# A change to a kernel

A Trainium2 kernel in raw Bass. Each change is traced through the code before it is run; then its result is given, and at the end why.

## The inputs

From the reference program:

~~~python
kernel_name = 'mk_xattn_ffn_d4_seqx_r8_94c0ba'
~~~

The reference program's inputs, by name, type and shape:

~~~text
x: float32 [32, 64, 128]
ctx_1024: float32 [32, 64, 128]
L0_xattn_ln1_g: float32 [128]
L0_xattn_ln1_b: float32 [128]
L0_xattn_ln2_g: float32 [128]
L0_xattn_ln2_b: float32 [128]
L0_xattn_Wq: float32 [128, 1024]
L0_xattn_Wkv: float32 [128, 2048]
L0_xattn_Wo: float32 [1024, 128]
L0_ffn_ln_gamma: float32 [128]
L0_ffn_ln_beta: float32 [128]
L0_ffn_fc1_q: int32 [128, 512]
L0_ffn_fc1_scales: float32 [1, 512]
L0_ffn_fc1_bias: float32 [512]
L0_ffn_fc2_q: int32 [512, 128]
L0_ffn_fc2_scales: float32 [4, 128]
L0_ffn_fc2_bias: float32 [128]
L1_xattn_Wq: float32 [128, 128]
L1_xattn_bq: float32 [128]
L1_xattn_Wk: float32 [128, 128]
L1_xattn_bk: float32 [128]
L1_xattn_Wv: float32 [128, 128]
L1_xattn_bv: float32 [128]
L1_xattn_Wo: float32 [128, 128]
L1_xattn_bo: float32 [128]
L1_ffn_w_r1: float32 [128, 32]
L1_ffn_b_r1: float32 [32]
L1_ffn_w_r2: float32 [32, 8]
L1_ffn_b_r2: float32 [8]
L1_ffn_w_h1: float32 [128, 32]
L1_ffn_b_h1: float32 [32]
L1_ffn_w_h2: float32 [32, 1]
L1_ffn_b_h2: float32 [1]
L1_ffn_expert_w1: float32 [8, 256, 64]
L1_ffn_expert_b1: float32 [8, 64]
L1_ffn_expert_w2: float32 [8, 64, 384]
L1_ffn_expert_b2: float32 [8, 384]
L1_ffn_w_s1: float32 [256, 64]
L1_ffn_b_s1: float32 [64]
L1_ffn_w_s2: float32 [64, 384]
L1_ffn_b_s2: float32 [384]
L1_ffn_shared_weight: float32 []
L1_ffn_w_f1: float32 [128, 256]
L1_ffn_b_f1: float32 [256]
L1_ffn_w_f2: float32 [256, 128]
L1_ffn_b_f2: float32 [128]
L1_ffn_integration_weight: float32 [128]
L1_ffn_mu: float32 [128]
L2_xattn_Wq: float32 [128, 128]
L2_xattn_bq: float32 [128]
L2_xattn_Wk: float32 [128, 128]
L2_xattn_bk: float32 [128]
L2_xattn_Wv: float32 [128, 128]
L2_xattn_bv: float32 [128]
L2_xattn_Wo: float32 [128, 128]
L2_xattn_bo: float32 [128]
L2_ffn_W_in: float32 [128, 512]
L2_ffn_b_in: float32 [512]
L2_ffn_W_out: float32 [512, 128]
L2_ffn_b_out: float32 [128]
L3_xattn_Wq: float32 [128, 128]
L3_xattn_bq: float32 [128]
L3_xattn_Wk: float32 [128, 128]
L3_xattn_bk: float32 [128]
L3_xattn_Wv: float32 [128, 128]
L3_xattn_bv: float32 [128]
L3_xattn_Wo: float32 [128, 128]
L3_xattn_bo: float32 [128]
L3_ffn_gate_w: float32 [8, 128]
L3_ffn_weight: float32 [8, 128, 128]
~~~

## The kernel

This version passes the check below. Parts that the changes do not touch are left out, as marked.

~~~python
from contextlib import ExitStack
import numpy as np
import concourse.bass as bass
from concourse import mybir
F32 = mybir.dt.float32
BF16 = mybir.dt.bfloat16
I32 = mybir.dt.int32
U32 = mybir.dt.uint32
ALU = mybir.AluOpType
ACT = mybir.ActivationFunctionType
AX = mybir.AxisListType
B, S, D = 32, 64, 128
P = 128
TILES = B * S // P
BANKS = 8
# ... lines 16 to 23 left out
E, HE = 8, 64
EC = E * HE // P
C1 = 512
MAGIC = 12582912.0
class At:
    def __init__(self, n, pair=None):
        self.n, self.pair = n, pair
    def __sub__(self, k):
        return At(self.n - k, self.pair)
    def times(self, a, b=0):
        v = a * self.n + b
        return v if self.pair is None else self.pair * (2 * a) + v
    def valid(self, tiles):
        return 0 <= self.n < tiles
class Banks:
    def __init__(self):
        self.count = [0] * BANKS
    def plan(self, order, tiles, last):
        fills = Fills({job: b if isinstance(b, tuple) else (b, b) for job, b, _ in order})
        for step in range(tiles + last):
            for job, _, lag in order:
                if 0 <= step - lag < tiles:
                    k = fills.banks[job][(step - lag) % 2]
                    fills.at[job, step - lag] = self.count[k]
                    self.count[k] += 1
        fills.per_pair = [sum((b[0] == k) + (b[1] == k) for b in fills.banks.values()) for k in range(BANKS)]
# ... lines 50 to 57 stand in the diff
        return fills
class Fills:
    def __init__(self, banks):
        self.at, self.banks, self.per_pair = {}, banks, None
    def bank(self, job, t):
        b = self.banks[job]
        return b[t.n] if isinstance(b, dict) else b[t.n % 2]
    def before(self, job, t, more=0):
        v = self.at[job, t.n] + more
        return v if t.pair is None else t.pair * self.per_pair[self.bank(job, t)] + v
def run_steps(engine, tiles, last, body):
    for n in range(tiles + last):
        body(At(n))
# ... lines 71 to 97 left out
def build(nc, A, out, stop=99):
    banks = Banks()
    ctx = ExitStack()
    with ctx:
# ... lines 102 to 123 left out
        def col(table, at, name, i=0, n=1):
# ... lines 125 to 164 left out
        used = {"n": 0}
        def carve(n, start=None, dt=None):
            if start is not None:
                used["n"] = start
            a = arena[:, used["n"]:used["n"] + n]
            used["n"] += n
            assert used["n"] <= ARENA, used
            return a
# ... lines 173 to 179 left out
        full = [sem(f"bank_full{k}") for k in range(BANKS)]
        free = [sem(f"bank_free{k}") for k in range(BANKS)]
        def fill(pe, plan, job, t):
            pe.wait_ge(free[plan.bank(job, t)], plan.before(job, t, 1))
        def filled(eng, plan, job, t):
            eng.wait_ge(full[plan.bank(job, t)], plan.before(job, t, 1))
        def stored(eng, plan, job, t):
            eng.wait_ge(free[plan.bank(job, t)], plan.before(job, t, 2))
        pe_parts, act_parts, dve_parts, pool_parts, sp_parts = [], [], [], [], []
# ... lines 189 to 201 left out
        def sp_load_be2(sp):
            sp.wait_ge(zeroed, 1)
            for q in range(3):
                for n in range(2):
                    sp.dma_start(be2[32 * q + E * n:32 * q + E * (n + 1), n, :], A["b_e2"]).then_inc(loaded_be2, 16)
            sel = A["const"][0:E, slice(CONST["sel"][0], CONST["sel"][0] + EC * P)].rearrange("e (c h k) -> e c h k", c=EC, h=2)
            masks = sel32.rearrange("e (m h k) -> e m h k", m=len(MASKS), h=2)
            for n in range(2):
                for h in range(2):
                    sp.dma_start(masks[E * n:E * (n + 1), n:6:2, h, :], sel[:, 1 - h:EC - h, h, :]).then_inc(loaded_sel, 16)
                sp.dma_start(masks[E * n:E * (n + 1), 6, n, :], sel[:, n * (EC - 1), n, :]).then_inc(loaded_sel, 16)
# ... lines 213 to 215 left out
        def sp_load_w1f(sp):
            def put(name, src, rows=slice(0, P), a=0, width=None):
                s0, s1 = W1S[name][0], W1F[src][0]
                n = width or W1F[src][1]
                sp.dma_start(w1f[rows, s0 + a:s0 + a + n], A["w1f"][0:rows.stop - rows.start, s1:s1 + n]).then_inc(loaded_w1f, 16)
            x0 = W1S["e1x"][0]
            to = w1f[:, x0:x0 + 1024].rearrange("p (w c h k) -> p w c h k", w=2, c=EC, h=2)
            s0 = W1F["e1x"][0]
# ... lines 224 to 260 left out
        f1_derived_ready = sem("f1_derived_ready")
# ... lines 262 to 328 left out
        def dve_setup2(dve):
# ... lines 330 to 341 left out
            nc.vector.tensor_scalar(dv("sw"), dv("tanh"), 0.5, 0.5, ALU.mult, ALU.add).then_inc(f1_derived_ready, 1)
# ... lines 343 to 353 left out
            m.then_inc(f1_derived_ready, 1)
# ... lines 355 to 358 left out
        class Norm:
            def __init__(self, name, i):
                self.i, self.tiles = i, 0
                self.stats_done, self.var_done, self.eps_added, self.rstd_done, self.y_ready = (
                    sem(f"{name}_{x}") for x in ("stats", "var", "eps", "rstd", "y"))
# ... lines 364 to 366 left out
            def stats(self, dve, src, t, base):
                u, n = t.n % 2, t.times(1, base + 1)
                carry(dve, "dve")
                nc.vector.bn_stats(st[:, u, self.i, :], src).then_inc(self.stats_done, 1)
                dve.wait_ge(self.stats_done, n)
                carry(dve, "dve")
                nc.vector.bn_aggr(mv[:, u, self.i, :], st[:, u, self.i, :]).then_inc(self.var_done, 1)
            def root(self, pool, t, base):
                u, n = t.n % 2, t.times(1, base + 1)
                pool.wait_ge(self.var_done, n)
                pool.tensor_tensor(ve[:, u, self.i:self.i + 1], mv[:, u, self.i, 1:2], epsv[:, 0:1], ALU.add) \
                    .then_inc(self.eps_added, 1)
                pool.wait_ge(self.eps_added, n)
                pool.tensor_tensor(rstd[:, u, self.i:self.i + 1], ve[:, u, self.i:self.i + 1], epsv[:, 1:2], ALU.pow) \
                    .then_inc(self.rstd_done, 1)
            def apply(self, dve, src, t, base):
                u, n = t.n % 2, t.times(1, base + 1)
                dve.wait_ge(self.rstd_done, n)
                nc.vector.tensor_scalar(yln[:, u, self.i, :], src, mv[:, u, self.i, 0:1], rstd[:, u, self.i:self.i + 1],
                                        ALU.subtract, ALU.mult).then_inc(self.y_ready, 1)
# ... lines 387 to 395 left out
        def cols(table, t, n=P):
            return table[:, t.n * n:(t.n + 1) * n] if t.pair is None else table[:, bass.ds(t.times(n), n)]
        def xt(t):
            return cols(x_tok, t)
        class Tail:
# ... lines 401 to 410 left out
            def add(self, dve, t, job="out", scale=None, stats=True):
# ... lines 412 to 416 left out
                if scale is None:
                    nc.vector.tensor_tensor(xt(t), xt(t), ps(k, P), ALU.add).then_inc(free[k], 1)
# ... lines 419 to 423 left out
            def stats(self, dve, t, job="out"):
                stored(dve, self.plan, job, t)
                self.norm.stats(dve, xt(t), t, self.base)
            def root(self, pool, t):
                self.norm.root(pool, t, self.base)
            def turned(self, dve, t):
# ... lines 430 to 432 left out
                elif t.pair is not None:
                    dve.wait_ge(full[k], self.plan.before(self.job, t, 1 - self.plan.per_pair[k]))
            def apply(self, dve, t):
                if not self.double:
                    self.turned(dve, t)
                self.norm.apply(dve, xt(t), t, self.base)
            def add_bias(self, pool, t):
                n = len(self.bias)
                if n:
                    pool.wait_ge(self.norm.y_ready, t.times(1, self.base + 1))
                for k, b in enumerate(self.bias):
                    b = yln[:, t.n % 2, self.norm.i, :] if isinstance(b, str) else b
                    if k:
                        pool.wait_ge(self.bias_added, t.times(n, k))
                    carry(pool, "pool")
                    pool.tensor_tensor(xt(t), xt(t), b, ALU.add).then_inc(self.bias_added, 1)
            def stats2(self, dve, t):
                dve.wait_ge(self.norm.y_ready, t.times(1, self.base + 1))
# ... lines 451 to 456 left out
            def turn(self, pe, t):
                norm, base = (normB, self.base2) if self.double else (self.norm, self.base)
                k = self.plan.bank(self.job, t)
                fill(pe, self.plan, self.job, t)
                pe.wait_ge(norm.y_ready, t.times(1, base + 1))
                nc.tensor.transpose(ps(k, P), yln[:, t.n % 2, norm.i, :], ident).then_inc(full[k], 1)
            def store(self, act, t):
                k = self.plan.bank(self.job, t)
                filled(act, self.plan, self.job, t)
                if self.affine:
                    m = nc.scalar.activation(cols(lnT, t), ps(k, P), ACT.Identity, bias=vec(self.affine + "_b"),
                                             scale=vec(self.affine + "_g"))
                else:
                    m = nc.scalar.activation(cols(lnT, t), ps(k, P), ACT.Copy)
                m.then_inc(free[k], 1)
                if self.ready is not None:
                    stored(act, self.plan, self.job, t)
                    act.sem_inc(self.ready, 1)
        def lnT_of(eng, tail, t):
            if tail.ready is not None:
                eng.wait_ge(tail.ready, t.times(1, 1))
# ... lines 478 to 580 left out
        def a0_act(act, step):
# ... lines 582 to 605 left out
            if t.valid(TILES):
                u, k = t.n % 2, a0.bank("lat", t)
                filled(act, a0, "lat", t)
                nc.scalar.activation(kvT[:, u, :, 0:S], ps(k, P).rearrange("p (b k) -> p b k", b=2), ACT.Identity,
                                     bias=vec("ln1_b"), scale=vec("ln1_g"))
                nc.scalar.activation(kvT[:, u, :, S:P], ps(k, P, P).rearrange("p (b k) -> p b k", b=2), ACT.Identity,
                                     bias=vec("ln2_b"), scale=vec("ln2_g")).then_inc(free[k], 1)
# ... lines 613 to 640 left out
        def a0_dve(dve, step):
# ... lines 642 to 644 left out
            if t.valid(TILES):
                for b in range(2):
                    filled(dve, a0, f"s{b}a", t)
                    filled(dve, a0, f"s{b}b", t)
                    nc.vector.tensor_reduce(negmax0[:, b, :], psum[:, 2 * b:2 * b + 2, :].rearrange("p a (g k) -> p (a g) k", g=4),
                                            AX.X, ALU.max, negate=True).then_inc(a0_max, 1)
# ... lines 651 to 818 left out
        a1_ctile, a1_max, a1_exp, a1_rsum, a1_probs = (
            sem(f"a1_{x}") for x in ("ctile", "max", "exp", "rsum", "probs"))
# ... lines 821 to 868 left out
        def a1_act(act, step):
# ... lines 870 to 876 left out
            if t.valid(TILES):
# ... lines 878 to 882 left out
                nc.scalar.activation(qk1[:, u, 1, :], ps(k, P, P), ACT.Identity, bias=vec("a1_bk")).then_inc(free[k], 1)
# ... lines 884 to 891 left out
        def a1_dve(dve, step):
# ... lines 893 to 898 left out
            if t.valid(TILES):
                u, k = t.n % 2, a1.bank("s", t)
                filled(dve, a1, "s", t)
                nc.vector.tensor_reduce(sm1[:, u, 0:1], ps(k, P), AX.X, ALU.max, negate=True).then_inc(a1_max, 1)
# ... lines 903 to 943 left out
        TC = C1 // P
        N1 = B * S // C1
        SRC = ("s", "A", "B")
        ITER = range(2)
        ALPHA, BETA, GATE = range(3)
        SIDE = {"A": slice(0, HE), "B": slice(HE, P)}
        def turns():
            return [((0, 0), None, 1, None), ((1, 0), (0, 0), None, None), ((0, 1), (1, 0), None, None), ((1, 1), (0, 1), 2, None),
                    ((2, 0), (1, 1), 3, 0), ((3, 0), (2, 0), None, 1), ((2, 1), (3, 0), None, None), ((3, 1), (2, 1), None, None)]
        def pe_turn(new, old, routed, ended):
# ... lines 954 to 957 left out
            first = [] if new[0] or new[1] else [("R", 0, 0, None)]
            order = first + (at("O") if new[1] == 0 and new[0] else []) + at("H", 0) + at("H", 1)
# ... lines 960 to 975 left out
        def act_turn(new, old, routed, ended):
            def at(kind, arg=None):
                return [(kind, *new, arg)]
            def of(kind):
                return [(kind, *old, None)] if old else []
            first = [] if new[0] or new[1] else [("R", 0, 0, None)]
            order = first + (at("O") if new[1] == 0 and new[0] else []) + at("H", 0) + at("H", 1) + at("H", 2) + at("H", 3) + at("H", "s")
            order = order[:-2] + [("K", 0, 0, None)] + order[-2:] + [("R", 1, 0, None)] + at("O") + [("K", 1, 0, None)] if first else order
            order += of("F") + ([("R", routed, 0, None)] if routed and not first else []) + at("C", BETA)
            routing = [("K", routed, 0, None)] if routed and not first else []
            if new[1] == 0:
                order += of("ha") + at("D") + at("W") + routing + at("C", GATE)
            else:
                order += at("D") + routing + at("C", GATE) + of("ha") + at("C", ALPHA)
            return order
        def dve_turn(new, old, routed, ended):
            def at(kind, arg=None):
                return [(kind, *new, arg)]
            def of(kind):
                return [(kind, *old, None)] if old else []
            first = [] if new[0] or new[1] else [("L", 0, 0, None), ("K", 0, 0, None)]
            order = first
            for m in MASKS:
                order = order + at("M", m)
            if old and old[1] == 0:
                order += of("V")
            order += [("L", 1, 0, None), ("K", 1, 0, None)] if first else []
            order += at("err") + at("clamp") + ([("L", routed, 0, None)] if routed and not first else [])
            routing = [("K", routed, 0, None)] if routed and not first else []
            if new[1] == 0:
                order += of("G") + ([("Z", ended, 1, None)] if ended is not None else []) + at("S") + routing + at("U") + at("E")
# ... lines 1007 to 1016 stand in the diff
                return [f"h{it}{arg}"]
            if kind == "M":
                return [f"m{it}{arg}"]
            if kind == "B":
                return [f"c{it}A{arg}", f"c{it}B{arg}"]
            if kind == "X":
                return [f"c{it}s{p}" for p in shared_parts(it, arg)]
            return {"R": ["rh"], "L": ["lg"], "O": ["oh"], "W": ["cwA", "cwB"], "Z": ["xo"], "F": [f"hh{it}", f"f1{it}0", f"f1{it}1"],
# ... lines 1025 to 1034 stand in the diff
        f1_Hm = carve(2 * len(MASKS) * C1).rearrange("p (n k t) -> p n k t", n=2, k=len(MASKS))
        f1_bb = carve(2 * 3 * C1).rearrange("p (n s t) -> p n s t", n=2, s=3)
        f1_Hs = w0[:, 0:2 * C1].rearrange("p (n t) -> p n t", n=2)
        f1_cw = w0[:, 2 * C1:8 * C1].rearrange("p (n s t) -> p n s t", n=2, s=3)
        f1_tg = f1_H[:, :, 0:3, :]
        f1_ta = [sclA[:, 0:12, :].rearrange("p h d -> p (h d)").rearrange("p (s t) -> p s t", s=3),
                 prjB[:, 0:12, :].rearrange("p h d -> p (h d)").rearrange("p (s t) -> p s t", s=3)]
        f1_N = [sclA[:, 12:16, :].rearrange("p h d -> p (h d)"),
                prjB[:, 12:16, :].rearrange("p h d -> p (h d)")]
        f1_lg = sb("f1_lg", [P, 2, TC, E])
# ... lines 1045 to 1055 left out
        def s1(name):
# ... lines 1057 to 1062 left out
        def tiles_ready(eng, tail, t):
            eng.wait_ge(free[tail.plan.banks["lnt"][0]], t.times(TC, tail.plan.at["lnt", 0] + TC + 1))
        def w1(name, a=0, b=None, rows_=slice(0, P)):
            s0, n = W1S[name]
            return w1f[rows_, s0 + a:s0 + (n if b is None else b)]
        def f1_pe(pe, x):
            kind, c, it, arg = x
            t, n = At(c), c % 2
            X = lnT[:, c * C1:(c + 1) * C1]
# ... lines 1072 to 1074 left out
            if kind == "R":
                tiles_ready(pe, tail_a1, t)
                k = start("rh")
                nc.tensor.matmul(ps(k), w1("rh"), X, start=True, stop=True).then_inc(full[k], 1)
# ... lines 1079 to 1105 left out
            if kind == "M":
# ... lines 1107 to 1109 left out
                nc.tensor.matmul(ps(k), selb[:, MASKS.index(arg), :], f1_ohT[:, n, :], start=True, stop=True).then_inc(full[k], 1)
# ... lines 1111 to 1119 left out
            if kind == "X":
# ... lines 1121 to 1127 left out
                for s, p in zip("AB", shared_parts(it, arg)):
                    k, r = start(f"c{it}s{p}"), SIDE[s]
                    nc.tensor.matmul(ps(k), w1("s2", p * D, (p + 1) * D, r), f1_Hs[r, n, :], start=True, stop=True).then_inc(full[k], 1)
# ... lines 1131 to 1136 left out
                    nc.tensor.matmul(ps(k), w1("f1", j * P, (j + 1) * P), f1_N[n], start=True, stop=True).then_inc(full[k], 1)
# ... lines 1138 to 1153 left out
        def f1_act(act, x):
            kind, c, it, arg = x
# ... lines 1156 to 1159 left out
            if kind == "R":
                k = take("rh")
                nc.scalar.activation(f1_rb[:, n, :], psum[0:32, k, :], ACT.Gelu, bias=vec("b_r1")[0:32, :]).then_inc(free[k], 1)
# ... lines 1163 to 1165 left out
            if kind == "O":
                k = take("oh")
                nc.scalar.activation(f1_ohT[:, n, :], psum[0:96, k, :].bitcast(BF16)[:, 0:C1], ACT.Copy).then_inc(free[k], 1)
# ... lines 1169 to 1172 left out
            if kind == "H":
                k = take(f"h{it}{arg}")
                o, b = (f1_Hs[:, n, :], col(v1f, VECS, "b_s1")) if arg == "s" else (f1_H[:, n, arg, :], be1[:, arg:arg + 1])
                nc.scalar.activation(o, ps(k), ACT.Gelu, bias=b).then_inc(free[k], 1)
            if kind == "C":
                jobs = [("A", arg), ("B", arg)] + [("s", p) for p in shared_parts(it, arg)]
                for s, p in jobs:
# ... lines 1180 to 1183 left out
                    else:
                        o = f1_tg[:, n, i, :] if p == GATE else f1_ta[n][:, i, :]
                        bias = (dv("hbg") if p == GATE else dv("hba")) if s == "s" else 0.0
                        m = nc.scalar.activation(o, ps(k), ACT.Tanh, bias=bias, scale=0.5)
                    m.then_inc(free[k], 1)
            if kind == "D":
                act.preload_act_table_set("natural_log_exp_and_others")
                act.wait_ge(f1_clamped[n], nth(c, 2, it + 1))
                nc.scalar.activation(f1_lb[:, n, :, :], f1_lb[:, n, :, :], ACT.Exp).then_inc(f1_exped[n], 1)
                act.wait_ge(f1_exped[n], nth(c, 2, it + 1))
                nc.scalar.activation(f1_lb[:, n, :, :], f1_lb[:, n, :, :], ACT.Ln, bias=1.0).then_inc(f1_log[n], 1)
                act.preload_act_table(ACT.Gelu)
            if kind == "F":
                k, r = take(f"hh{it}"), SIDE["B"]
                nc.scalar.activation(f1_bb[r, n, 0, :], psum[r, k, :], ACT.Gelu, bias=col(v1f, VECS, "b_h1")[r, :]).then_inc(free[k], 1)
                for j in range(2):
                    k = take(f"f1{it}{j}")
                    nc.scalar.activation(f1_bb[:, n, 1 + j, :], ps(k), ACT.Gelu, bias=vec("b_f1", j)).then_inc(free[k], 1)
            if kind == "ha":
# ... lines 1203 to 1205 left out
                nc.scalar.activation(f1_lb[:, n, 0, :], ps(k), ACT.Tanh, bias=dv("hbh2"), scale=0.5).then_inc(free[k], 1)
        def f1_dve(dve, x, chain):
            kind, c, it, arg = x
            t, n = At(c), c % 2
            X = lnT[:, c * C1:(c + 1) * C1]
# ... lines 1211 to 1255 left out
            if kind == "M":
# ... lines 1257 to 1259 left out
                nc.vector.tensor_tensor(f1_Hm[:, n, MASKS.index(arg), :], f1_H[:, n, j, :], ps(k), ALU.mult).then_inc(free[k], 1)
# ... lines 1261 to 1280 left out
            if kind == "E":
                o, err = (lb, f1_N[n]) if it else (tg, f1_V[:, n, :])
# ... lines 1283 to 1306 left out
            if kind == "G":
# ... lines 1308 to 1312 left out
                stored(dve, f1, f"f2{it}", t)
                stored(dve, f1, f"ha{it}", t)
                link(nc.vector.scalar_tensor_tensor(out=lb[:, 1, :], in0=lb[:, 0, :], scalar=1.0, in1=lb[:, 1, :], op0=ALU.add, op1=ALU.mult))
                nc.vector.tensor_tensor(X, X, lb[:, 1, :], ALU.add).then_inc(f1_x[n], 1)
            if kind == "Z":
                k = f1.bank("xo", t)
                filled(dve, f1, "xo", t)
                nc.vector.tensor_tensor(cols(x_tok, t, C1), cols(x_tok, t, C1), ps(k), ALU.add).then_inc(free[k], 1)
        def f1_dve_setup(dve):
            dve.wait_ge(f1_derived_ready, 1)
# ... lines 1323 to 1343 stand in the diff
        pe_parts.append(f1_pe_run)
        act_parts.append(f1_act_run)
        dve_parts.append(f1_dve_run)
        def f1_over(eng):
            for c in range(N1 - 2, N1):
                stored(eng, f1, "xo", At(c))
        def sp_load_later(sp):
            f1_over(sp)
            for name, dst, src in LATER:
# ... lines 1353 to 1387 stand in the diff
                        fill(pe, a, f"s{i}", t)
                        for b in range(2):
                            nc.tensor.matmul(psum[b * S:(b + 1) * S, a.bank(f"s{i}", t), 0:QUAD * S], identb[r, r], m23b[r, n - 2, 0:QUAD * S],
                                             start=True, stop=False)
                    stored(pe, a, "qk", t)
                    pe.wait_ge(spread, t.times(1, 1))
                    for i in range(4):
                        r, k = slice(i * 32, (i + 1) * 32), a.bank(f"s{i}", t)
                        for b in range(2):
# ... lines 1397 to 1407 stand in the diff
                        for r in range(2):
                            w = wgt(n, "v").rearrange("p (g q c) -> p g q c", q=2, c=DH2)[:, :, r, :]
# ... lines 1410 to 1423 stand in the diff
                        fill(pe, a, f"t{i}", t)
                        for j in range(4):
# ... lines 1426 to 1439 stand in the diff
                    for i in range(2):
                        stored(pe, a, f"t{i}", t)
                    for g in range(HALF):
                        for b in range(2):
# ... lines 1444 to 1451 stand in the diff
                    fill(pe, a, "qk", t)
# ... lines 1453 to 1467 stand in the diff
                        act.wait_ge(a_built, 2 * (n - 1))
                    if t.n >= 2:
                        filled(act, a, "av", t - 2)
                    for r in range(2):
                        rows_ = slice(r * S, (r + 1) * S)
# ... lines 1473 to 1526 stand in the diff
                    dve.wait_ge(maxed, t.times(1, 1))
                    for i in range(4):
# ... lines 1529 to 1544 stand in the diff
                    dve.wait_ge(inverted, t.times(1, 1))
# ... lines 1546 to 1559 stand in the diff
                        pool.wait_ge(a_half, 2 * (n - 1))
                    if t.n >= 2:
# ... lines 1562 to 1583 stand in the diff
                dve.wait_ge(a_half, 2 * (n - 1) - 1)
# ... lines 1585 to 1597 stand in the diff
        used["n"] = 0
        hid2 = carve(FC * B * S).rearrange("p (c t) -> p c t", c=FC)
        hq2 = carve(2 * FC * P).rearrange("p (u c t) -> p u c t", u=2, c=FC)
        hr2 = carve(2 * FC * P).rearrange("p (u c t) -> p u c t", u=2, c=FC)
        win2 = carve(F0)
        win2t, wout2 = (mat(w2f, W2F, name).rearrange("p (c k) -> p c k", c=FC) for name in ("in", "out"))
        small, n_small = pack([("win_inv", FC), ("win_scale", FC), ("wout_inv", FC), ("wout_scale", FC), ("gelu", FC),
                               ("x_max", 1), ("x_all", 1), ("x_scale", 1), ("x_inv", 1),
                               ("h_maxes", FC * CHUNKS), ("h_max", 1), ("h_all", 1), ("h_scale", 1), ("h_inv", 1)])
        small2 = sb("small2", [P, n_small])
        def sm(name, i=0, n=None):
            s0, w = small[name]
# ... lines 1610 to 1643 left out
        def f2_dve_first(dve):
            def link(m):
                f2_link(dve, m)
            def top(name, plan, job, done):
                k = plan.bank(job, T0)
                filled(dve, plan, job, T0)
                nc.vector.tensor_reduce(sm(name)[0:1, :], psum[0:1, k, 0:P], AX.X, ALU.max).then_inc(done, 1)
                dve.wait_ge(done, 1)
# ... lines 1652 to 1661 left out
            nc.vector.tensor_reduce(sm("x_max"), lnT[:, :], AX.X, ALU.max, apply_absolute_value=True).then_inc(f2_xmax, 1)
# ... lines 1663 to 1680 left out
            nc.vector.tensor_reduce(sm("h_max"), sm("h_maxes"), AX.X, ALU.max).then_inc(f2_hmax, 1)
# ... lines 1682 to 1684 left out
        def f2_pe_first(pe):
            def all_largest(name, plan, own, top, job, job_all):
                pe.wait_ge(own, 1)
# ... lines 1688 to 1700 left out
            for i in range(CHUNKS):
                pe.wait_ge(f2_xq, i + 1)
                for c in range(FC):
                    k = f2h.bank(f"h{i}{c}", T0)
                    fill(pe, f2h, f"h{i}{c}", T0)
                    nc.tensor.matmul(ps(k), win2[:, c * P:(c + 1) * P], lnT[:, i * C1:(i + 1) * C1], start=True, stop=True).then_inc(full[k], 1)
# ... lines 1707 to 1731 left out
        def f2_act(act, step):
            t = step
            if t.valid(TILES):
# ... lines 1735 to 1738 left out
                nc.scalar.activation(hr2[:, t.n % 2, :, :], h, ACT.Identity, bias=MAGIC, scale=sm("h_scale")).then_inc(f2_rounded, 1)
# ... lines 1740 to 1787 left out
        f3_step, f3_gap, f3_exp, f3_weights, f3_pair, f3_y, f3_chain, f3_added = (
            sem(f"f3_{x}") for x in ("step", "gap", "exp", "weights", "pair", "y", "chain", "added"))
# ... lines 1790 to 1807 left out
        def f3_act(act):
            def exps(g):
                act.wait_ge(f3_gap, g + 1)
                nc.scalar.activation(ex3[:, slice(*G3[g])], gap3[:, slice(*G3[g])], ACT.Exp).then_inc(f3_exp, 1)
# ... lines 1812 to 1823 left out
        def f3_dve(dve):
# ... lines 1825 to 1829 left out
            def weights(g):
# ... lines 1831 to 1834 left out
                nc.vector.tensor_copy(lg3[:, r, :], ps(k, n_ * E, a * E)).then_inc(free[k], 1)
# ... lines 1836 to 1872 left out
        def f3_pool(pool):
            for n in range(TILES):
# ... lines 1875 to 1882 left out
                pool.tensor_tensor(xt(At(n)), sum3[:, u, :], y3[:, u, :], ALU.add).then_inc(f3_added, 1)
# ... lines 1884 to 1950 left out
    x0, a1, f1, a2, a3 = "L0_xattn_", "L1_xattn_", "L1_ffn_", "L2_xattn_", "L3_xattn_"
# ... lines 1952 to 1994 left out
~~~

## The check

Each version is built for the chip and then run in the instruction-level simulator with its race detector on. The run must end, and the outputs must be finite and agree with the reference within bounds. A version can fail by a data race, a semaphore race, a deadlock, NaN or inf, wrong values, a read of memory that it has not written, or a refusal by the build. The simulator fills memory that was never written with NaN and refuses most reads of bytes that still belong to an earlier tile.

## Change 1, to the kernel above

~~~diff
--- before.py
+++ after.py
@@ -50,8 +50,7 @@
         return fills
     def plan_jobs(self, jobs):
         fills = Fills({})
-        for i, (job, n) in enumerate(jobs):
-            k = i % BANKS
+        for job, n, k in jobs:
             fills.banks.setdefault(job, {})[n] = k
             fills.at[job, n] = self.count[k]
             self.count[k] += 1
@@ -1007,10 +1006,36 @@
             else:
                 order += at("S") + routing + of("G") + at("U") + at("E") + at("P")
             return order
-        def finish(engine):
-            a, b = N1 - 2, N1 - 1
-            return {"pe": [("Z", a, 1, None), ("F", b, 1, None), ("ha", b, 1, None), ("G", b, 1, None), ("Z", b, 1, None)],
-                    "act": [("F", b, 1, None), ("ha", b, 1, None)], "dve": [("Z", a, 1, None), ("G", b, 1, None), ("Z", b, 1, None)]}[engine]
+        LAST, PREV = N1 - 1, N1 - 2
+        def of_last(kind, arg=None):
+            return (kind, LAST, 1, arg)
+        def of_prev(kind):
+            return (kind, PREV, 1, None)
+        PE_END = [of_last("B", BETA), of_last("X", BETA), of_last("B", GATE), of_last("X", GATE), ("lnt0", 0), ("lnt0", 1),
+                  of_last("B", ALPHA), of_last("X", ALPHA), of_prev("ha"), of_prev("G"), ("qk", 0), ("qk", 1), ("s", 0), ("v", 0),
+                  of_last("F"), ("v", 1), ("lnt0", 2), of_last("ha"), ("s", 1), ("qk", 2), ("lnt0", 3), of_last("G"), of_prev("Z"),
+                  ("t", 0), ("qk", 3), ("lnt0", 4), of_last("Z")]
+        ACT_END = [of_last("C", BETA), of_last("D"), of_last("C", GATE), ("lnt0", 0), ("lnt0", 1), of_last("C", ALPHA), of_prev("ha"),
+                   ("qk", 0), ("qk", 1), ("v", 0), of_last("F"), ("v", 1), ("lnt0", 2), of_last("ha"), ("exp table", 0), ("qk", 2), ("lnt0", 3),
+                   ("s", 0), ("t", 0), ("qk", 3), ("lnt0", 4)]
+        DVE_END = [of_last("err"), of_last("clamp"), ("own", 0), ("own", 1), of_last("S"), ("apply", 0), ("apply", 1), of_last("U"), of_last("E"),
+                   of_last("P"), of_prev("G"), ("max", 0), ("own", 2), ("s", 0), ("apply", 2), ("own", 3), of_prev("Z"), ("max", 1), ("s", 1),
+                   ("apply", 3), of_last("G"), ("own", 4), ("apply", 4), of_last("Z")]
+        POOL_END = [("root", 0), ("root", 1), ("own", 0), ("own", 1), ("km", 0), ("km", 1), ("root", 2), ("own", 2), ("root", 3), ("km", 2),
+                    ("own", 3), ("root", 4), ("km", 3), ("own", 4)]
+        END_BANKS = {("ha1", PREV): 7, ("f21", PREV): 4, ("hh1", LAST): 5, ("f110", LAST): 6, ("f111", LAST): 7, ("ha1", LAST): 4,
+                     ("f21", LAST): 6, ("xo", PREV): 4, ("xo", LAST): 4}
+        ATT_BANKS = {"s0": 0, "s1": 1, "s2": 2, "s3": 3, "lnt": 4, "v": 6, "ot": 7, "t1": 5, "t0": 4, "out": 7, "av": 6, "qk": 7, "lnt0": 5}
+        ATT_PE = [("s", 4), ("lnt", 9), ("v", 5), ("ot", 7), ("t", 5), ("out", 7), ("av", 6), ("qk", 2), ("lnt0", 1)]
+        ATT_ACT = [("lnt", 9), ("v", 5), ("ot", 7), ("t", 5), ("qk", 2), ("lnt0", 1), ("s", 4)]
+        ATT_DVE = [("own", 0), ("max", 4), ("tail", 8), ("add", 7), ("s", 4), ("rsum", 6), ("stats", 7), ("av", 6), ("apply", 0)]
+        ATT_POOL = [("root", 0), ("km", 2), ("tail", 7), ("bias", 8), ("own", 1)]
+        ATT_LAST = 9
+        def att_steps(order, done=()):
+            return [x for step in range(TILES + ATT_LAST) for x in ((kind, step - lag) for kind, lag in order)
+                    if 0 <= x[1] < TILES and x not in done]
+        def att_outputs(kind):
+            return {"s": ["s0", "s1", "s2", "s3"], "t": ["t1", "t0"]}.get(kind, [kind])
         def outputs(x):
             kind, c, it, arg = x
             if kind == "H":
@@ -1025,10 +1050,22 @@
                     "ha": [f"ha{it}"], "G": [f"f2{it}"]}[kind]
         def shared_parts(it, p):
             return {BETA: (BETA, GATE), GATE: (ALPHA,) if it else (), ALPHA: ()}[p]
-        pe_order = [x for turn in turns() for x in pe_turn(*turn)] + finish("pe")
-        act_order = [x for turn in turns() for x in act_turn(*turn)] + finish("act")
-        dve_order = [x for turn in turns() for x in dve_turn(*turn)] + finish("dve")
-        f1 = banks.plan_jobs([(job, x[1]) for x in pe_order for job in outputs(x)])
+        def until(order, end):
+            return order[:order.index(end[0])] + end
+        pe_order = until([x for turn in turns() for x in pe_turn(*turn)], PE_END)
+        act_order = until([x for turn in turns() for x in act_turn(*turn)], ACT_END)
+        dve_order = until([x for turn in turns() for x in dve_turn(*turn)], DVE_END)
+        a2_pe, a2_act, a2_dve, a2_pool = (att_steps(order, done) for order, done in (
+            (ATT_PE, pe_order), (ATT_ACT, act_order), (ATT_DVE, dve_order), (ATT_POOL, POOL_END)))
+        a2_pool = POOL_END + a2_pool
+        f1_jobs = []
+        pe_order_first = sum(len(outputs(x)) if len(x) == 4 else 1 for x in pe_order[:pe_order.index(of_prev("ha"))])
+        for x in pe_order + a2_pe:
+            for job in outputs(x) if len(x) == 4 else att_outputs(x[0]):
+                k = END_BANKS.get((job, x[1]), ATT_BANKS.get(job))
+                turning = len(f1_jobs) < pe_order_first
+                f1_jobs.append((job, x[1], len(f1_jobs) % BANKS if turning or k is None else k))
+        f1 = banks.plan_jobs(f1_jobs)
         used["n"] = 0
         f1_V = carve(2 * C1).rearrange("p (n t) -> p n t", n=2)
         f1_H = carve(2 * EC * C1).rearrange("p (n c t) -> p n c t", n=2, c=EC)
@@ -1323,21 +1360,32 @@
             nc.vector.memset(f1_oh, 0.0)
             for n in range(2):
                 nc.vector.tensor_scalar(f1_cw[:, n, 0, :], f1_cw[:, n, 0, :], 0.0, dv("sw"), ALU.mult, ALU.add)
+        first_tiles = {}
         def f1_pe_run(pe):
             pe.wait_ge(loaded_w1f, 16 * W1F_LOADS)
             pe.wait_ge(f1_derived_ready, 2)
             for x in pe_order:
-                f1_pe(pe, x)
+                if len(x) == 2:
+                    first_tiles["pe"](pe, *x)
+                else:
+                    f1_pe(pe, x)
         def f1_act_run(act):
             act.wait_ge(f1_derived_ready, 1)
             act.wait_ge(loaded_w1f, 16 * W1F_LOADS)
             act.preload_act_table(ACT.Gelu)
             for x in act_order:
-                f1_act(act, x)
+                if len(x) == 2:
+                    first_tiles["act"](act, *x)
+                else:
+                    f1_act(act, x)
         def f1_dve_run(dve):
             chain = [0]
             f1_dve_setup(dve)
+            first_tiles["build"](dve)
             for x in dve_order:
+                if len(x) == 2:
+                    first_tiles["dve"](dve, *x)
+                    continue
                 f1_dve(dve, x, chain)
                 if x in (("K", 1, 0, None), ("M", 1, 0, MASKS[-1])):
                     f2_dve_weights(dve, x[0] == "M")
@@ -1353,35 +1401,36 @@
                 sp.dma_start(dst, src).then_inc(loaded[name], 16)
         sp_parts.append(sp_load_later)
         HALF = H2 // 2
-        used["n"] = 0
+        used["n"] = 10 * C1
         QUAD = H2 // 4
         km = carve(2 * 2 * QUAD * S).rearrange("p (u b h k) -> p u b h k", u=2, b=2, h=QUAD)
         qT2 = carve(2 * P).rearrange("p (u q) -> p u q", u=2)
         kT2 = carve(2 * P).rearrange("p (u k) -> p u k", u=2)
         e2 = carve(2 * H2 * S).rearrange("p (u h k) -> p u h k", u=2, h=H2)
         pT2 = carve(2 * HALF * P).rearrange("p (u g q) -> p u g q", u=2, g=HALF)
-        Vx = carve(2 * 2 * HALF * 18).rearrange("p (u g c) -> p u g c", u=2, c=18)
         o2 = carve(2 * D).rearrange("p (u d) -> p u d", u=2)
         oT2 = carve(P)
         rs2 = carve(2 * H2).rearrange("p (u h) -> p u h", u=2)
         max2 = carve(2 * H2).rearrange("p (u h) -> p u h", u=2)
+        assert used["n"] <= 24 * C1, used
+        used["n"] = 30 * C1
+        Vx = carve(2 * 2 * HALF * 18).rearrange("p (u g c) -> p u g c", u=2, c=18)
         head8 = carve(HALF)
         head4 = carve(QUAD)
         a_cleared, a_half, a_built = sem("a_cleared"), sem("a_half"), sem("a_built")
         def attention(n, before, bias, own=None):
-            late = 0 if own is None else 2
-            jobs = [("s0", 0, 2), ("s1", 1, 2), ("s2", 2, 2), ("s3", 3, 2), ("lnt", 4, 7), ("v", 6, 3), ("ot", 7, 5), ("t1", 5, 3), ("t0", 4, 3),
-                    ("out", 7, 5), ("av", 6, 4), ("qk", 7, 0)]
-            jobs = [(job, k, lag + late) for job, k, lag in jobs] + ([("lnt0", 5, 1)] if late else [])
-            a = banks.plan(jobs, TILES, 7 + late)
+            late = own is not None
+            if late:
+                a = f1
+            else:
+                a = banks.plan_jobs([(job, t, ATT_BANKS[job]) for kind, t in att_steps(ATT_PE) if kind != "lnt0" for job in att_outputs(kind)])
             if late:
                 before = Tail(a, own, job="lnt0", norm=normF)
             tail = Tail(a, bias)
             spread, maxed, exped, inverted = (sem(f"a{n}_{x}") for x in ("spread", "max", "exp", "rsum"))
-            def on_pe(pe, first):
-                step = first - late
-                t = step - 2
-                if t.valid(TILES):
+            def on_pe(pe, kind, n_tile):
+                t = At(n_tile)
+                if kind == "s":
                     u = t.n % 2
                     for i in range(4):
                         r = slice(i // 2 * S, (i // 2 + 1) * S)
@@ -1397,11 +1446,9 @@
                             m = nc.tensor.matmul(psum[b * S:(b + 1) * S, k, 0:QUAD * S], qT2[r, u, b * S:(b + 1) * S],
                                                  km[r, u, b, :, :].rearrange("p h k -> p (h k)"), start=False, stop=True)
                         m.then_inc(full[k], 1)
-                t = step - 7
-                if t.valid(TILES):
+                if kind == "lnt":
                     tail.turn(pe, t)
-                t = step - 3
-                if t.valid(TILES):
+                if kind == "v":
                     k = a.bank("v", t)
                     fill(pe, a, "v", t)
                     for b in range(2):
@@ -1410,14 +1457,12 @@
                             m = nc.tensor.matmul(psum[r * S:(r + 1) * S, k, b * S:(b + 1) * S], cT[:, t.n * P + b * S:t.n * P + (b + 1) * S],
                                                  w, start=True, stop=True)
                     m.then_inc(full[k], 1)
-                t = step - 5
-                if t.valid(TILES):
+                if kind == "ot":
                     k = a.bank("ot", t)
                     fill(pe, a, "ot", t)
                     stored(pe, a, "av", t)
                     nc.tensor.transpose(ps(k, P), o2[:, t.n % 2, :], ident).then_inc(full[k], 1)
-                t = step - 3
-                if t.valid(TILES):
+                if kind == "t":
                     pe.wait_ge(exped, t.times(1, 1))
                     for i in (1, 0):
                         k = a.bank(f"t{i}", t)
@@ -1426,14 +1471,12 @@
                             h = i * HALF + 2 * j
                             m = nc.tensor.transpose(ps(k, P, j * P), e2[:, t.n % 2, h:h + 2, :].rearrange("p h k -> p (h k)"), ident)
                         m.then_inc(full[k], 1)
-                t = step - 5
-                if t.valid(TILES):
+                if kind == "out":
                     k = a.bank("out", t)
                     fill(pe, a, "out", t)
                     stored(pe, a, "ot", t)
                     nc.tensor.matmul(ps(k, D), oT2, wgt(n, "o"), start=True, stop=True).then_inc(full[k], 1)
-                t = step - 4
-                if t.valid(TILES):
+                if kind == "av":
                     u, k = t.n % 2, a.bank("av", t)
                     fill(pe, a, "av", t)
                     stored(pe, a, "v", t)
@@ -1444,8 +1487,7 @@
                             m = nc.tensor.matmul(psum[b * S:(b + 1) * S, k, g * 18:(g + 1) * 18], pT2[:, u, g, b * S:(b + 1) * S],
                                                  Vx[:, u, b * HALF + g, :], start=True, stop=True)
                     m.then_inc(full[k], 1)
-                t = step
-                if t.valid(TILES):
+                if kind == "qk":
                     k = a.bank("qk", t)
                     if t.n == 0:
                         have(pe, "cT")
@@ -1453,15 +1495,15 @@
                     nc.tensor.matmul(ps(k, P, P), wgt(n, "k"), cols(cT, t), start=True, stop=True)
                     lnT_of(pe, before, t)
                     nc.tensor.matmul(ps(k, P), wgt(n, "q"), cols(lnT, t), start=True, stop=True).then_inc(full[k], 1)
-                if late and (first - 1).valid(TILES):
-                    before.turn(pe, first - 1)
-            def on_act(act, first):
-                step = first - late
-                t = step - 7
-                if t.valid(TILES):
+                if kind == "lnt0":
+                    before.turn(pe, t)
+            def on_act(act, kind, n_tile):
+                t = At(n_tile)
+                if kind == "exp table":
+                    act.preload_act_table(ACT.Exp)
+                if kind == "lnt":
                     tail.store(act, t)
-                t = step - 3
-                if t.valid(TILES):
+                if kind == "v":
                     u, k = t.n % 2, a.bank("v", t)
                     filled(act, a, "v", t)
                     if t.n == 0:
@@ -1473,54 +1515,46 @@
                         m = nc.scalar.activation(Vx[rows_, u, :, r * 9:r * 9 + DH2],
                                                  ps(k, D)[rows_, :].rearrange("p (g c) -> p g c", c=DH2), ACT.Copy)
                     m.then_inc(free[k], 1)
-                t = step - 5
-                if t.valid(TILES):
+                if kind == "ot":
                     k = a.bank("ot", t)
                     filled(act, a, "ot", t)
                     nc.scalar.activation(oT2, ps(k, P), ACT.Copy).then_inc(free[k], 1)
-                t = step - 3
-                if t.valid(TILES):
+                if kind == "t":
                     u = t.n % 2
                     for i in (1, 0):
                         k = a.bank(f"t{i}", t)
                         filled(act, a, f"t{i}", t)
                         nc.scalar.activation(pT2[:, u, 4 * i:4 * i + 4, :], ps(k), ACT.Copy).then_inc(free[k], 1)
-                t = step
-                if t.valid(TILES):
+                if kind == "qk":
                     u, k = t.n % 2, a.bank("qk", t)
                     filled(act, a, "qk", t)
                     if t.n >= 2:
                         filled(act, a, "s3", t - 2)
                     nc.scalar.activation(kT2[:, u, :], ps(k, P, P), ACT.Identity, bias=vec(f"a{n}_bk"))
                     nc.scalar.activation(qT2[:, u, :], ps(k, P), ACT.Identity, bias=bqs[:, n - 1:n], scale=DH2 ** -0.5).then_inc(free[k], 1)
-                if late and (first - 1).valid(TILES):
-                    before.store(act, first - 1)
-                t = step - 2
-                if t.valid(TILES):
+                if kind == "lnt0":
+                    before.store(act, t)
+                if kind == "s":
                     for i in range(4):
                         stored(act, a, f"s{i}", t)
                     nc.scalar.activation(e2[:, t.n % 2, :, :], e2[:, t.n % 2, :, :], ACT.Exp).then_inc(exped, 1)
-            def on_dve(dve, first):
-                step = first - late
-                if late and first.valid(TILES):
-                    if first.n == 0:
-                        f1_over(dve)
-                    before.norm.stats(dve, xt(first), first, before.base)
-                t = step - 2
-                if t.valid(TILES):
+            def on_dve(dve, kind, n_tile):
+                t = At(n_tile)
+                if kind == "own":
+                    if t.n % TC == 0:
+                        stored(dve, f1, "xo", At(t.n // TC))
+                    before.norm.stats(dve, xt(t), t, before.base)
+                if kind == "max":
                     u = t.n % 2
                     for i in range(4):
                         filled(dve, a, f"s{i}", t)
                     s = psum[:, 0:4, 0:QUAD * S].rearrange("p a (h k) -> p a h k", k=S)
                     nc.vector.tensor_reduce(max2[:, u, :], s, AX.X, ALU.max).then_inc(maxed, 1)
-                t = step - 6
-                if t.valid(TILES):
+                if kind == "tail":
                     tail.apply(dve, t)
-                t = step - 5
-                if t.valid(TILES):
+                if kind == "add":
                     tail.add(dve, t, stats=False)
-                t = step - 2
-                if t.valid(TILES):
+                if kind == "s":
                     u = t.n % 2
                     if t.n >= 2:
                         filled(dve, a, "t0", t - 2)
@@ -1529,16 +1563,13 @@
                         h = slice(i * QUAD, (i + 1) * QUAD)
                         nc.vector.tensor_tensor(e2[:, u, h, :], ps(i, QUAD * S).rearrange("p (h k) -> p h k", h=QUAD),
                                                 max2[:, u, h].unsqueeze(2).to_broadcast((P, QUAD, S)), ALU.subtract).then_inc(free[i], 1)
-                t = step - 4
-                if t.valid(TILES):
+                if kind == "rsum":
                     filled(dve, a, "av", t)
                     o = ps(a.bank("av", t), H2 * 9).rearrange("p (h c) -> p h c", c=9)
                     nc.vector.reciprocal(rs2[:, t.n % 2, :], o[:, :, DH2]).then_inc(inverted, 1)
-                t = step - 5
-                if t.valid(TILES):
+                if kind == "stats":
                     tail.stats(dve, t)
-                t = step - 4
-                if t.valid(TILES):
+                if kind == "av":
                     u, k = t.n % 2, a.bank("av", t)
                     if t.n >= 2:
                         filled(dve, a, "ot", t - 2)
@@ -1546,14 +1577,13 @@
                     o = ps(k, H2 * 9).rearrange("p (h c) -> p h c", c=9)
                     nc.vector.tensor_tensor(o2[:, u, :].rearrange("p (h c) -> p h c", c=DH2), o[:, :, 0:DH2],
                                             rs2[:, u, :].unsqueeze(2).to_broadcast((P, H2, DH2)), ALU.mult).then_inc(free[k], 1)
-                if late and first.valid(TILES):
-                    before.apply(dve, first)
-            def on_pool(pool, first):
-                step = first - late
-                if late and first.valid(TILES):
-                    before.root(pool, first)
-                t = step
-                if t.valid(TILES):
+                if kind == "apply":
+                    before.apply(dve, t)
+            def on_pool(pool, kind, n_tile):
+                t = At(n_tile)
+                if kind == "root":
+                    before.root(pool, t)
+                if kind == "km":
                     u = t.n % 2
                     stored(pool, a, "qk", t)
                     if t.n == 0:
@@ -1562,22 +1592,18 @@
                         filled(pool, a, "s3", t - 2)
                     pool.tensor_tensor(km[:, u, :, :, :], kT2[:, u, :].rearrange("p (b k) -> p b k", b=2).unsqueeze(2).to_broadcast((P, 2, QUAD, S)),
                                        head4.unsqueeze(1).unsqueeze(3).to_broadcast((P, 2, QUAD, S)), ALU.mult).then_inc(spread, 1)
-                t = step - 5
-                if t.valid(TILES):
+                if kind == "tail":
                     tail.root(pool, t)
-                t = step - 6
-                if t.valid(TILES):
+                if kind == "bias":
                     tail.add_bias(pool, t)
-                if late and (first - 1).valid(TILES):
-                    before.add_bias(pool, first - 1)
+                if kind == "own":
+                    before.add_bias(pool, t)
             def pool_clear(pool):
                 if n == 2:
-                    f1_over(pool)
+                    pool.wait_ge(f1_derived_ready, 2)
                     pool.wait_ge(crow_ready, 2)
                 pool.memset(Vx.rearrange("p u g c -> p (u g c)"), 0.0).then_inc(a_cleared, 1)
             def dve_build(dve):
-                if n == 2:
-                    f1_over(dve)
                 dve.wait_ge(a_cleared, n - 1)
                 head = mat(const, CONST, "head")
                 nc.vector.tensor_tensor(head8, head[:, 0:HALF], head[:, HALF:H2], ALU.add).then_inc(a_half, 1)
@@ -1585,13 +1611,19 @@
                 nc.vector.tensor_tensor(head4, head8[:, 0:QUAD], head8[:, QUAD:HALF], ALU.add).then_inc(a_half, 1)
                 nc.vector.tensor_copy(Vx.rearrange("p u g (r c) -> p (u g) r c", c=9)[:, :, :, DH2],
                                       mat(const, CONST, "half").unsqueeze(1).to_broadcast((P, 4 * HALF, 2))).then_inc(a_built, 2)
-            pe_parts.append(lambda e: run_steps(e, TILES, 7 + late, lambda s: on_pe(e, s)))
-            act_parts.append(lambda e: e.preload_act_table(ACT.Exp))
-            act_parts.append(lambda e: run_steps(e, TILES, 7 + late, lambda s: on_act(e, s)))
-            dve_parts.append(dve_build)
-            dve_parts.append(lambda e: run_steps(e, TILES, 7 + late, lambda s: on_dve(e, s)))
+            if late:
+                first_tiles["pe"], first_tiles["act"], first_tiles["dve"], first_tiles["build"] = on_pe, on_act, on_dve, dve_build
+            def run(e, on, order):
+                for kind, t in order:
+                    on(e, kind, t)
+            pe_parts.append(lambda e: run(e, on_pe, a2_pe if late else att_steps(ATT_PE)))
+            if not late:
+                act_parts.append(lambda e: e.preload_act_table(ACT.Exp))
+                dve_parts.append(dve_build)
+            act_parts.append(lambda e: run(e, on_act, a2_act if late else att_steps(ATT_ACT)))
+            dve_parts.append(lambda e: run(e, on_dve, a2_dve if late else att_steps(ATT_DVE)))
             pool_parts.append(pool_clear)
-            pool_parts.append(lambda e: run_steps(e, TILES, 7 + late, lambda s: on_pool(e, s)))
+            pool_parts.append(lambda e: run(e, on_pool, a2_pool if late else att_steps(ATT_POOL)))
             return tail
         tail_a2 = attention(2, None, [mat(rows, ROWS, "f2_bo")], own=[crow[:, 0, :]])
         CHUNKS = B * S // C1
~~~

### Trace

1. Hunks in order.
 - `plan_jobs` takes (job, n, k) triples, so banks are explicit.
 - `finish` is replaced by PE_END, ACT_END, DVE_END, POOL_END, END_BANKS, ATT_BANKS and the ATT_* step orders.
 - `until` cuts each f1 order at the first entry of its END list; f1 and attention 2 share one plan, `f1`.
 - The run loops dispatch 2-tuples to `first_tiles`; `build` moves before the f1 DVE loop.
 - The attention arena starts at 10*C1; Vx, head8 and head4 move to 30*C1.
 - Engine bodies are keyed by kind; `f1_over` becomes a per-chunk `stored(... "xo" ...)`; pool_clear waits on `f1_derived_ready` >= 2.

2. Constants: B*S = 2048, C1 = 512, so N1 = 4, TC = 4, TILES = 16. LAST = 3, PREV = 2. Chunk 3 holds tiles 12 to 15; tiles 0 to 4 lie in chunks 0 and 1.

3. Bank order for the f1 tail. PE_END from ("ha", 2) on uses explicit banks. `pe_order_first` counts jobs before `of_prev("ha")`, 2-tuples as one; "lnt0" gives one output each, so the count equals the jobs emitted. The "lnt0" 0 and 1 entries therefore rotate by `% BANKS`. `Fills.bank` reads the dict by t.n, so a per-tile bank is legal. But `tiles_ready` and DVE "s" use fixed banks: `ps(i, QUAD * S)` and `free[i]` need s_i in bank i, and `psum[:, 0:4, ...]` needs the same. ("s", 0) comes after ("ha", PREV), so ATT_BANKS s0..s3 = 0..3 hold.

4. Do the PE allocations deadlock on a bank? A fill waits for all earlier uses of its bank to be released. After ha(2) in 7 and f2(2) in 4: qk0 in 7 needs ha(2) freed by ACT; ACT_END has ha(2) before qk0. qk1 in 7 needs qk0 freed by ACT, next in order. s0 in 0..3 needs the last rotated jobs there freed by ACT, the last of them by "C" ALPHA, before qk in ACT_END. v0 is 6, F takes 5, 6, 7 (hh, f110, f111): f110 needs v0 freed by ACT, and ("v", 0) precedes F on ACT. f111 in 7 needs qk1. v1 in 6 needs f110 freed, F precedes v1. lnt0(2) in 5 needs hh freed. ha(3) in 4 needs f2(2) freed by DVE "G" prev, which comes right after P.

5. s1 then needs banks 0..3 freed by DVE ("s", 0), and DVE order is G(2), max 0, own 2, s 0. max 0 needs s0 filled on PE, which needs `spread` from Pool ("km", 0). Pool has root 0, root 1, own 0, own 1, km 0; root needs `var_done` from DVE own 0/1, early. km needs qk0 `stored`. "own" adds bias after apply 0/1, also before. The chain closes.

6. ("qk", 2) on PE in 7 needs f111 freed by ACT F. On ACT, qk 2 waits `filled` s3 of tile 0, satisfied by PE s 0. lnt0(3) in 5 needs lnt0(2) stored by ACT. G(3) on PE takes f21 in 6, after v1 stored. Z(2) is xo in 4, after ha(3) freed by ACT. G(3)'s operand on PE is f1_bb from F on ACT, earlier. t 0 takes t1 in 5 and t0 in 4: t1 needs lnt0(3) stored by ACT, which precedes ("s", 0) on ACT; t0 needs xo(2) freed by DVE Z(2).

7. DVE G(2) stands before max 0; Z(2) after own 3. Its PE Z(2) must follow G(2) on DVE; it does. DVE ("s", 0) writes e2; ACT exp follows. DVE apply 2 needs root 2 on Pool: Pool order km 0, km 1, root 2. km 1 needs qk1 stored: ACT early. root 2 needs own 2 of DVE. km 2 on Pool needs qk 2 stored and s3 of tile 0 filled, then own 3. ("s", 1) on DVE comes before apply 3; max 1 needs PE s 1, which follows `lnt0` 2 and ha(3); lnt0 2 needs apply 2, before. PE lnt0 3 needs apply 3, after s 1 on DVE; PE s 1 precedes it. km 1 precedes root 2 too. PE lnt0 4 needs apply 4, after G(3) on DVE; PE G(3) precedes. G(3) on DVE waits f2 filled and ha stored. It closes.

8. ACT after lnt0 3: s 0, t 0, qk 3, lnt0 4; qk 3 needs PE qk 3, which fills 7 after qk 2 stored and waits lnT tile 3. On ACT qk 3 waits s3 of tile 1, filled by PE s 1. Closed. `sum` after the end: PE resumes with att_steps minus done items; ("s", 2) and others follow in step order.

9. In the steps ATT_PE = s lag 4, lnt 9, v 5, t 5, qk 2, lnt0 1. Tile 5's lnt0 is step 6; at step 6 the order is s 2, v 1 (done), t 1, av 0, qk 4, lnt0 5. ATT_DVE at step 5: "own" 5, then "max" 1 done, then "apply" 5; step 6: own 6, max 2, add none, s 2, rsum 0. PE t 1 needs e2 of tile 1 from ACT ("s", 1), ACT lag 4 step 5, before t 1. ACT step 5: v 0 done, qk 3 done, lnt0 4 done, s 1. t1 of tile 1 in 5 follows lnt0 4. DVE s 2 waits `filled` t0 tile 0. Closed.

10. The chunk-boundary accesses: "own" waits xo of chunk t.n // TC at multiples of 4, so tile 12 waits xo(3). xo 0 and 1 are done before PE_END per the old Z order. Does `add_bias` on Pool write x_tok tiles of chunk 0 while DVE Z(2) writes chunk 2? Disjoint columns.

11. lnT is the risk. Store of "lnt0" writes lnT tile 0 while f1 reads X = lnT chunk c. Chunk 0 and 1 must be finished: G on DVE writes X, then Z on PE reads X. `stored` xo(0) at own 0 follows that Z's matmul, so chunk 0 is free. Tile 4 needs xo(1), waited at own 4. PE Z reads of chunk 1 precede it. Closed.

12. Arena overlap. f1_V takes 0 to 2*C1, f1_H 2 to 10 (EC = 4), f1_Hm 10 to 24 (7 masks, since `masks[..., 6, ...]` is the last), f1_bb 24 to 30. Attention starts at 10, km onward bounded by the assert at 24*C1, in f1_Hm. Sum: km 512, qT2 256, kT2 256, e2 2*16*64 = 2048, pT2 2048, o2 256, oT2 128, rs2 and max2 32 each: 5568 <= 14*512 = 7168. It fits. Vx, head8, head4 at 30*C1 lie above f1_bb, untouched by the f1 carves.

13. Who still reads f1_Hm when qT2, kT2 or km is written? f1_Hm(3) is written by DVE "M" and read by PE "B" and "X". ACT writes kT2 at qk0 after ACT "C" ALPHA, which took c1A/c1B of B ALPHA, the last "B" in PE_END. So all B and X matmuls completed. Pool km follows qk0's release. e2 by DVE after max 0. Closed.

14. Vx clear on Pool now waits only `f1_derived_ready` 2 and crow_ready. The old bytes above 30*C1 belonged to earlier layers' arena tiles. `f1_derived_ready` 2 comes from `dve_setup2`, whose place among those layers is left out. DVE's build stands after `f1_dve_setup`, so DVE is past attention 1's parts; head8 is ordered on DVE itself.

15. POOL_END order: does Pool block DVE's build? `a_cleared` waits on Pool pool_clear, which needs setup increments that DVE makes before. Closed. For n = 3, `dve.wait_ge(a_half, 2 * (n - 1) - 1)` and the head writes follow the same cadence.

16. Attention 3 uses the same arena at the same addresses; its plan comes from `banks.plan_jobs` in PE order, banks fixed, counts continuing from f1's. Between them is layer 2's FFN, using `used["n"] = 0` again. `tiles_ready` reads `tail.plan.banks["lnt"][0]` with `at["lnt", 0] + TC + 1`; it is called on tail_a1, whose plan is the old kind, so the tuple holds. Printed uses of tail_a2 go through `plan.bank` and `before`, which a dict serves. `turned` uses per_pair only if t.pair is set; `At(n)` has none.

17. ACT "exp table" loads Exp at ACT_END, after the last F (Gelu) and ha (Tanh). No Gelu follows in ACT_END. The skill's ScalarE page says a function missing from the active set gives wrong results without fault; Copy and Identity are fillers in every set. Closed.

18. DVE `until` cut: `end[0]` is err(3), preceded by the M entries and V; the list then gives clamp, S, U, E, P, G(2). The old dve_turn for (3,1) is S, G(2), U, E, P, so G(2) moves after P. Does P or U on chunk 3 use buffers that G(2) reads? lb is indexed by n = c % 2; chunk 2 has n = 0, chunk 3 n = 1. Separate. ACT ha(2) writes f1_lb[:, 0], after C ALPHA, and D(3) is n = 1. Separate.

19. Weighing: banks, arena lifetimes and queue orders close on the printed lines. Riskiest is the km/qT2 reuse of f1_Hm, closed by ACT's ("C", ALPHA) takes before ("qk", 0); next the Vx clear, whose earlier users are partly unseen. A pass is forecast.

Verdict before the run: it passes the check (chance of passing: 71 in 100).

### Result

The version deadlocked.

~~~text
DeadlockException: Deadlock detected!
simulate(): machine quiescent with 9 timeline(s) still parked — deadlock:
  Core 0: PE waits for DVE, DVE waits for PE.
  Core 0: PE is stuck at I-3469 (Matmult, kernel.py:461): normf_y (Sem168) is 3 and must be >= 4. DVE I-10720 (TensorScalarPtr, kernel.py:384) would add 1, but comes 9 instructions after I-10707, where DVE is stuck; 12 more instructions would add to it.
  Core 0: DVE is stuck at I-10707 (TensorTensor, kernel.py:1357): bank_full4 (Sem104) is 94 and must be >= 95. PE I-3480 (Matmult, kernel.py:1189) would add 1, but comes 8 instructions after I-3469, where PE is stuck; 72 more instructions would add to it.
  Core 0: SP is stuck at I-106 (EventSemaphore, just before kernel.py:1401): bank_free4 (Sem112) is 95 and must be >= 96. ACT I-7417 (Activation, kernel.py:1527) would add 1, but comes 5 instructions after I-7408, where ACT is stuck; 72 more instructions would add to it.
  Core 0: ACT is stuck at I-7408 (Activation, kernel.py:469): bank_full5 (Sem105) is 94 and must be >= 95. PE I-3469 (Matmult, kernel.py:461) would add 1, but PE is stuck at it; 51 more instructions would add to it.
  Core 0: PL is stuck at I-13126 (EventSemaphore, just before kernel.py:447): normf_y (Sem168) is 3 and must be >= 4. DVE I-10720 (TensorScalarPtr, kernel.py:384) would add 1, but comes 9 instructions 
~~~

## Trying a fix

PE is parked at I-3469, the `("lnt0", 3)` transpose: normf_y is 3 and needs 4, which DVE adds in `("apply", 3)`. DVE is parked at I-10707, `of_prev("Z")`, nine instructions earlier: bank_full4 is 94 and needs 95, from PE I-3480, the Z matmul queued after `("lnt0", 3)`. `PE_END` has lnt0 3, G, Z; `DVE_END` has Z, max 1, s 1, apply 3: a cycle. ACT, SP and PL only follow; PL's line is cut. Z must precede lnt0 3 on PE, which keeps bank 4's job order. A separate slip in the same change: the removed `late and` guards kept "own", "apply", "root" and "lnt0" out of attention 3, likely called without `own`, but `att_steps` now emits them there, beyond the jobs planned. `run` must skip them.

~~~diff
--- before.py
+++ after.py
@@ -1014,5 +1014,5 @@
         PE_END = [of_last("B", BETA), of_last("X", BETA), of_last("B", GATE), of_last("X", GATE), ("lnt0", 0), ("lnt0", 1),
                   of_last("B", ALPHA), of_last("X", ALPHA), of_prev("ha"), of_prev("G"), ("qk", 0), ("qk", 1), ("s", 0), ("v", 0),
-                  of_last("F"), ("v", 1), ("lnt0", 2), of_last("ha"), ("s", 1), ("qk", 2), ("lnt0", 3), of_last("G"), of_prev("Z"),
+                  of_last("F"), ("v", 1), ("lnt0", 2), of_last("ha"), ("s", 1), ("qk", 2), of_prev("Z"), ("lnt0", 3), of_last("G"),
                   ("t", 0), ("qk", 3), ("lnt0", 4), of_last("Z")]
         ACT_END = [of_last("C", BETA), of_last("D"), of_last("C", GATE), ("lnt0", 0), ("lnt0", 1), of_last("C", ALPHA), of_prev("ha"),
@@ -1616,5 +1616,6 @@
             def run(e, on, order):
                 for kind, t in order:
-                    on(e, kind, t)
+                    if late or kind not in ("own", "apply", "root", "lnt0"):
+                        on(e, kind, t)
             pe_parts.append(lambda e: run(e, on_pe, a2_pe if late else att_steps(ATT_PE)))
             if not late:
~~~

Z of chunk 2 on PE needs only G of chunk 2 on DVE and bank 4 released by ACT ha, both earlier, so DVE reaches apply 3 and lnt0 3 proceeds. Bank 4 keeps ha, xo, t0. The later END entries and steps close on recounting, and the filter leaves attention 3 exactly its planned jobs. The remaining risk is a race the deadlock hid, chiefly in left-out lines that share the moved arena or read the attention plans. Chance of passing: 73 in 100.

The patched version passed the check.

The run confirms that the deadlock is gone; the patched version was not run on a chip. The swap in `PE_END` cures the cycle and drops no wait; `("lnt0", 3)` and chunk 3's G now queue behind Z of chunk 2. "Z must precede lnt0 3 on PE" is too strong: Z behind `("apply", 3)` in `DVE_END` also breaks it. The forecast's "needs only" rests on PE's left-out Z branch, a guess, as is attention 3's call without `own`. No run tested the `run` filter alone.

## Why change 1 failed

The rule comes from the code and from the Trainium skill's PSUM page: VectorE is strict FIFO and matmuls run in program order, so a cycle of waits between the two queues never ends.

Before the change, `finish` gave PE and DVE their Z entries in one order, and attention 2's tiles came on each queue only after all of them.

A chip would hang too, because these are real semaphore waits on in-order queues.

The trace in hindsight. Step 7 went wrong. It says "PE lnt0 3 needs apply 3, after s 1 on DVE; PE s 1 precedes it", and ends "It closes". It checked s 1 but not `of_prev("Z")`, which also stands before `("apply", 3)` in `DVE_END`. For Z it checked only that PE's Z follows DVE's G of chunk 2, never that DVE's Z needs PE's.

Step 6 had already made the same miss: xo(2) in bank 4 was followed for its free bank, not for the place of its matmul. Step 19's claim that the queue orders close falls with them.

Step 12 miscounts: km is 2*2*4*64 = 1024, so the sum is 6080, still within 7168. Step 18 puts V among the entries just before err of chunk 3, but in that turn `old` is (2, 1), so `dve_turn` adds no V there; the verdict does not depend on it.

Step 16 took attention 3 to be covered by its plan and did not follow the entries that its step orders emit. That fault is a likely one: no run showed it, and the patched version skips those entries.

To carry over. When hand-written per-engine orders replace a step loop, list for each entry every item ahead of it on its queue, and follow each of those items to its partner on the other engine's list. Checking only the entry's own producer misses a cycle through an item in between.
